# A change to a kernel

A Trainium2 kernel in raw Bass. Each change is traced through the code before it is run; then its result is given, and at the end why.

## The inputs

From the reference program:

~~~python
kernel_name = 'mk_xattn_ffn_d1_seqx_r2_2a2aad'
~~~

The reference program's inputs, by name, type and shape:

~~~text
x: float32 [4, 2048, 512]
ctx_1024: float32 [4, 128, 512]
mask_BxS2_bf1: bool [4, 128]
L0_xattn_Wq: float32 [512, 1024]
L0_xattn_bq: float32 [1024]
L0_xattn_Wk: float32 [512, 1024]
L0_xattn_bk: float32 [1024]
L0_xattn_Wv: float32 [512, 1024]
L0_xattn_bv: float32 [1024]
L0_xattn_Wo: float32 [1024, 512]
L0_xattn_bo: float32 [512]
L0_ffn_W_r: float32 [512, 512]
L0_ffn_W_k: float32 [512, 512]
L0_ffn_W_v: float32 [512, 512]
L0_ffn_mu_r: float32 [512]
L0_ffn_mu_k: float32 [512]
~~~

## The kernel

This version passes the check below. Parts that the changes do not touch are left out, as marked.

~~~python
import numpy as np
import concourse.bass as bass
from concourse import mybir
from contextlib import ExitStack
F32, F32R, U8 = mybir.dt.float32, mybir.dt.float32r, mybir.dt.uint8
ALU, ACT, AX = mybir.AluOpType, mybir.ActivationFunctionType, mybir.AxisListType
P = 128
B, S, D = 4, 2048, 512
KEYS, HEADS, DH = 128, 16, 64
HD = HEADS * DH
DC = D // P
PAIRS = HEADS // 2
TOK = 256
TT = TOK // P
TPB = S // TOK
TILES = B * TPB
# ... lines 17 to 22 left out
ONE = 1
# ... lines 24 to 27 left out
def norm_stages(nc, t):
# ... lines 29 to 32 left out
    st = small[:, 0:6, :].rearrange("p a b -> p (a b)").rearrange("p (j s) -> p j s", j=TT)
    mv = small[:, 6:8, :]
    ve, y0, ya, rstd, nmr = (small[:, i, :] for i in range(8, 13))
    def statistics(dve, n):
        dve.wait_ge(xa_in, 16 * n + 16)
        for j in range(TT):
            nc.vector.bn_stats(st[:, j, :], xa[:, j, :]).then_inc(stats, 1)
        dve.drain()
        for j in range(TT):
            nc.vector.bn_aggr(mv[:, j, :], st[:, j, :]).then_inc(stats, 1)
        dve.wait_ge(stats, 2 * TT * n + 2 * TT)
        nc.vector.tensor_scalar(ve, mv[:, :, 1], EPS, None, ALU.add).then_inc(var_ready, 1)
# ... lines 45 to 49 left out
    def rstd_newton(dve, n):
        dve.wait_ge(ln_y0, 2 * n + 2)
        dve.wait_ge(xn_ready, TT * n)
# ... lines 53 to 56 left out
        nc.vector.tensor_scalar(ya, ya, -0.5, 1.5, ALU.mult, ALU.add).then_inc(newton, 1)
# ... lines 58 to 68 left out
def part1(nc, t, d):
    with ExitStack() as ctx:
# ... lines 71 to 77 left out
        ctxn = sb("ctxn", [P, B, D])
        c_h, c_l = sb("c_h", [P, DC, B * KEYS], F32R), sb("c_l", [P, DC, B * KEYS], F32R)
        kout_h, kout_l = sb("kout_h", [P, 4, B * KEYS], F32R), sb("kout_l", [P, 4, B * KEYS], F32R)
# ... lines 81 to 85 left out
        mask8 = sb("mask8", [P, B, KEYS], U8)
        mask = kout_h[:, 3, :].bitcast(F32).rearrange("p (b k) -> p b k", b=B)
        sel = kout_l[:, 3, :].bitcast(F32).rearrange("p (b k) -> p b k", b=B)
        diag, ranked = (v32[:, i, :].rearrange("p (b k) -> p b k", b=B) for i in range(2))
        of_batch = sb("of_batch", [P, 4, B])
# ... lines 91 to 93 left out
        small_in, mask_in, ctx_in = sem("small_in"), sem("mask_in"), sem("ctx_in")
        raw_in = [sem(f"raw_in{i}") for i in range(3)]
        w_hi, wlo_pool, wlo_dve = sem("w_hi"), sem("wlo_pool"), sem("wlo_dve")
        dve_step = sem("p1_dve_step")
        sel_ready = sem("sel_ready")
        ctx_t, c_hi, c_lo = sem("ctx_t"), sem("c_hi"), sem("c_lo")
        k_mm, k_hi, k_lo = sem("k_mm"), sem("k_hi"), sem("k_lo")
        v_mm, v_f, v_hi, v_lo = sem("v_mm"), sem("v_f"), sem("v_hi"), sem("v_lo")
        kv_out = [sem(f"kv_out{i}") for i in range(4)]
        statistics, rsqrt_seed, rstd_newton, normalise = norm_stages(nc, t)
        jobs = []
        for w, th, tl in ((d["Wk"], wk_h, wk_l), (d["Wv"], wv_h, wv_l), (d["Wq"], t["wq_h"], t["wq_l"])):
            v = w.rearrange("(c p) n -> p c n", p=P)
            for i in range(2):
                n = slice(512 * i, 512 * i + 512)
                jobs.append((v[:, :, n], th[:, :, n], tl[:, :, n]))
        v = d["Wo"].rearrange("(c p) n -> p c n", p=P)
        jobs += [(v[:, 4 * i:4 * i + 4, :], t["wo_h"][:, 4 * i:4 * i + 4, :], t["wo_l"][:, 4 * i:4 * i + 4, :]) for i in range(2)]
        def raw_ready(eng, i):
            eng.wait_ge(raw_in[i % 3], 16 * (i // 3 + 1))
        with nc.Block() as block:
            @block.sync
            def _(sp):
                sp.dma_start(mask8[:, :, :], d["mask"].partition_broadcast(P)).then_inc(mask_in, 16)
                sp.dma_start(ident[:, :], d["ident"]).then_inc(mask_in, 16)
                sp.dma_start(ramp[:, :], d["ramp"]).then_inc(mask_in, 16)
                sp.dma_start(ramp_col[:, :], d["ramp_col"]).then_inc(mask_in, 16)
                sp.dma_start(ctxn[:, :, :], d["ctx"].rearrange("b k d -> k b d")).then_inc(ctx_in, 16)
                sp.wait_ge(filled, 2)
                for i, m in enumerate((kout_h, kout_l)):
                    sp.dma_start(d["fill"][i:i + 1, :], m[0:1, 0:2, :].bitcast(F32).rearrange("p a n -> p (a n)")).then_inc(fill_out, 16)
                x_t = d["x"].rearrange("(n j p) d -> n p j d", p=P, j=TT)
                for i, (src, _, _) in enumerate(jobs):
                    if i >= 3:
                        sp.wait_ge(wlo_pool, i - 2)
                        sp.wait_ge(wlo_dve, i - 2)
                    sp.dma_start(raw[i % 3], src).then_inc(raw_in[i % 3], 16)
                    if i == 1:
                        sp.dma_start(bk_col[:, :], d["bk"].rearrange("(c p) -> p c", p=P), allow_slow_non_contiguous=True).then_inc(small_in, 16)
                        sp.dma_start(t["bq_col"][:, :], d["bq"].rearrange("(c p) -> p c", p=P), allow_slow_non_contiguous=True).then_inc(small_in, 16)
                        sp.dma_start(t["bo_row"][:, :], d["bo"].partition_broadcast(P)).then_inc(small_in, 16)
                    if i == 4:
                        sp.wait_ge(ctx_t, DC)
                        sp.dma_start(bv_row, d["bv"].partition_broadcast(P)).then_inc(bv_in, 16)
                    if i == 2:
                        sp.dma_start(t["xa"], x_t[0]).then_inc(t["xa_in"], 16)
                sp.wait_ge(t["xn_ready"], TT)
                sp.dma_start(t["xa"], x_t[1]).then_inc(t["xa_in"], 16)
                sp.wait_ge(small_in, 48)
            @block.scalar
            def _(act):
                nc.scalar.preload_act_table_set("natural_log_exp_and_others")
# ... lines 146 to 163 stand in the diff
                    nc.scalar.activation(c_h[:, c, :], ps[4 + c][:, :], ACT.Identity).then_inc(c_hi, 1)
                weight_hi(1)
                rsqrt_seed(act, 0)
                weight_hi(2)
                for j in range(TT):
                    normalise(act, 0, j)
                act.wait_ge(small_in, 48)
                act.wait_ge(fill_out, 32)
                for c in range(PAIRS):
                    act.wait_ge(k_mm, c + 1)
                    if c >= 4:
                        act.wait_ge(kv_out[c % 4], 32)
                    nc.scalar.activation(kout_h[:, c % 4, :], ps[c % 4][:, :], ACT.Identity,
                                         bias=bk_col[:, c:c + 1]).then_inc(k_hi, 1)
                    if c:
                        store_keys(c - 1)
                    if c in (1, 4, 6):
                        weight_hi({1: 3, 4: 4, 6: 5}[c])
                store_keys(PAIRS - 1)
                for i in range(2 * B):
                    act.wait_ge(v_f, i + 1)
                    act.wait_ge(kv_out[i % 4], 32 * (PAIRS // 4 + i // 4))
                    nc.scalar.activation(kout_h[:, i % 4, :], v32[:, i % 2, :], ACT.Identity).then_inc(v_hi, 1)
                    if i:
                        store_values(i - 1)
                    if i in (1, 3):
                        weight_hi(6 + i // 2)
                store_values(2 * B - 1)
                for i in range(4):
                    act.wait_ge(kv_out[i], 32 * (PAIRS + 2 * B) // 4)
            @block.gpsimd
            def _(pool):
                nc.gpsimd.memset(kout_h[:, 0:2, :].bitcast(F32), 0.0).then_inc(filled, 1)
                nc.gpsimd.memset(kout_l[:, 0:2, :].bitcast(F32), 1.0).then_inc(filled, 1)
                for i, (_, th, tl) in enumerate(jobs):
                    pool.wait_ge(w_hi, i + 1)
                    nc.gpsimd.tensor_tensor(tl[:, 0:2, :], raw[i % 3][:, 0:2, :], th[:, 0:2, :], ALU.subtract).then_inc(wlo_pool, 1)
            @block.vector
            def _(dve):
                steps = [0]
                def chained(ins):
                    steps[0] += 1
                    ins.then_inc(dve_step, 1)
                    dve.wait_ge(dve_step, steps[0])
                bcast = lambda x: x.unsqueeze(1).broadcast_to([P, B, KEYS])
                dve.wait_ge(mask_in, 64)
                chained(nc.vector.tensor_copy(mask[:, :, :], mask8[:, :, :]))
                chained(nc.vector.tensor_tensor(diag[:, :, :], mask[:, :, :], bcast(ident[:, :]), ALU.mult))
                chained(nc.vector.tensor_tensor(ranked[:, :, :], mask[:, :, :], bcast(ramp[:, :]), ALU.mult))
                chained(nc.vector.tensor_reduce(best[:, :], ranked[:, :, :], axis=AX.X, op=ALU.max))
                chained(nc.vector.tensor_reduce(mcol[:, :], diag[:, :, :], axis=AX.X, op=ALU.add))
                chained(nc.vector.tensor_scalar(first[:, :], best[:, :], ramp_col[:, 0:1], None, ALU.is_equal))
                chained(nc.vector.tensor_tensor(first[:, :], first[:, :], mcol[:, :], ALU.mult))
                chained(nc.vector.tensor_scalar(nfirst[:, :], first[:, :], -1.0, None, ALU.mult))
                for b in range(B):
                    chained(nc.vector.tensor_scalar(ranked[:, b, :], mask[:, b, :], nfirst[:, b:b + 1], first[:, b:b + 1], ALU.mult, ALU.add))
                nc.vector.tensor_tensor(sel[:, :, :], ranked[:, :, :], diag[:, :, :], ALU.add).then_inc(sel_ready, 1)
# ... lines 221 to 236 left out
                for c in range(PAIRS):
                    dve.wait_ge(k_hi, c + 1)
                    if c >= 4:
                        dve.wait_ge(kv_out[c % 4], 32)
                    nc.vector.scalar_tensor_tensor(kout_l[:, c % 4, :], ps[c % 4][:, :], bk_col[:, c:c + 1],
                                                   kout_h[:, c % 4, :], ALU.add, ALU.subtract).then_inc(k_lo, 1)
                    if c in (2, 5, 7):
                        weight_lo(3 + c // 3)
                def value_lo(i):
                    dve.wait_ge(v_hi, i + 1)
                    nc.vector.tensor_tensor(kout_l[:, i % 4, :], v32[:, i % 2, :], kout_h[:, i % 4, :], ALU.subtract).then_inc(v_lo, 1)
                dve.wait_ge(bv_in, 16)
                for i in range(2 * B):
                    half = i // B
                    dve.wait_ge(v_mm, i + 1)
                    if i >= 2:
                        dve.wait_ge(v_lo, i - 1)
                    nc.vector.tensor_tensor(v32[:, i % 2, :], ps[i % 4][:, :], bv_row[:, half * 512:half * 512 + 512], ALU.add).then_inc(v_f, 1)
# ... lines 255 to 258 left out
                value_lo(2 * B - 1)
            @block.tensor
            def _(pe):
                pe.wait_ge(ctx_in, 16)
                pe.wait_ge(sel_ready, 1)
                for c in range(DC):
                    for b in range(B):
# ... lines 266 to 269 left out
                for c in range(PAIRS):
# ... lines 271 to 273 left out
                    if c >= 4:
                        pe.wait_ge(k_lo, c - 3)
# ... lines 276 to 279 left out
                for i in range(2 * B):
                    half, b = i // B, i % B
                    n, key = slice(half * 512, half * 512 + 512), slice(b * KEYS, (b + 1) * KEYS)
                    if b == 0:
                        pe.wait_ge(wlo_pool, 3 + half)
                        pe.wait_ge(wlo_dve, 3 + half)
                    if i < 4:
                        pe.wait_ge(k_lo, PAIRS - 3 + i)
# ... lines 288 to 293 left out
def part2(nc, t, d):
    with ExitStack() as ctx:
# ... lines 296 to 318 left out
        nmax, nmax_t = sb("nmax", [P, TT, HEADS]), sb("nmax_t", [PAIRS, 2, TOK], F32R)
        xr = sb("xr", [P, TT, D])
# ... lines 321 to 323 left out
        pq, px, py = [bank("pq0"), bank("pq1")], [bank("px0"), bank("px1")], [bank("py0"), bank("py1")]
# ... lines 325 to 328 left out
        xr_in, m_in, x1_out = sem("xr_in"), sem("m_in"), sem("x1_out")
# ... lines 330 to 334 left out
        oh_done, ol_done, xb_done = sem("oh_done"), sem("ol_done"), sem("xb_done")
        y_mm, y_read, x1_done = sem("y_mm"), sem("y_read"), sem("x1_done")
        AHEAD = 2
        x_t = d["x"].rearrange("(n j p) d -> n p j d", p=P, j=TT)
        x1_t = d["x1"].rearrange("(n j p) d -> n p j d", p=P, j=TT)
        def steps(eng, step):
            step(0, 0, 0, first=True, opens=True)
            with eng.Fori(0, B - 1) as b:
# ... lines 343 to 347 left out
            with eng.Fori(0, (TPB - 4) // 2) as i:
                step(i * 2 + (B - 1) * TPB + 1, B - 1, 1)
                step(i * 2 + (B - 1) * TPB + 2, B - 1, 0)
            step(TILES - 3, B - 1, 1, third_next=False)
            step(TILES - 2, B - 1, 0, third_next=False, after_next=False)
            step(TILES - 1, B - 1, 1, third_next=False, after_next=False, next_tile=False)
# ... lines 354 to 358 left out
        HALF = [slice(0, PAIRS // 2), slice(PAIRS // 2, PAIRS)]
        with nc.Block() as block:
            @block.sync
            def _(sp):
                def key_slice(part, b, r, half):
                    return d[part][r, HALF[half], bass.ts(b, KEYS)]
                def load_kg(b, half):
                    for h in range(2):
                        r = slice(h * DH, (h + 1) * DH)
                        sp.dma_start(kg[r, HALF[half], h, :].bitcast(F32), key_slice("k_h", b, r, half)).then_inc(kg_in[half], 16)
                def load_k(b, half):
                    for h in range(2):
                        r, p = slice(h * DH, (h + 1) * DH), HALF[half]
                        sp.dma_start(kz_h[r, p, h, :].bitcast(F32), key_slice("k_h", b, r, half)).then_inc(k_in[half], 16)
                        sp.dma_start(kz_l[r, p, h, :].bitcast(F32), key_slice("k_l", b, r, half)).then_inc(k_in[half], 16)
                        sp.dma_start(kb[0:DH, p, h, :].bitcast(F32), key_slice("k_h", b, r, half)).then_inc(k_in[half], 16)
                def load_v(b, half):
                    for part, to in (("v_h", v1_h), ("v_l", vz_l)):
                        src = d[part][:, bass.ts(b, 1), :].rearrange("p o (c h e) -> p (o c) h e", h=2, e=DH)
                        for h in range(2):
                            sp.dma_start(to[:, HALF[half], h, h * DH:(h + 1) * DH].bitcast(F32),
                                         src[:, HALF[half], h, :]).then_inc(v_in[half], 16)
                def load_x(n, to, s):
                    sp.dma_start(to[:, :, :], x_t[n]).then_inc(s, 16)
                def max_row(n, half):
                    sp.wait_ge(maxt_done, 2 * n + half + 1)
                    sp.dma_start(q_l[DH:DH + 1, half * PAIRS:(half + 1) * PAIRS, :].bitcast(F32),
                                 nmax_t[:, half, :].bitcast(F32)).then_inc(m_in, 16)
                sp.dma_start(mb[:, 0:1], t["mask_bias"][:, 0:1]).then_inc(mb_in[0], 16)
                for half in range(2):
                    load_kg(0, half)
# ... lines 390 to 393 left out
                for half in HALF:
                    sp.dma_start(kb[DH:DH + 1, half, :, :].bitcast(F32),
                                 d["fill"][1:2, :].rearrange("o (c h k) -> o c h k", c=PAIRS // 2, h=2)).then_inc(const_in, 16)
                for half in range(2):
                    load_k(0, half)
                for half in range(2):
                    load_v(0, half)
                sp.wait_ge(xn_ready, 2 * TT)
                load_x(2, xa, xa_in)
                max_row(0, 0)
                def store(R):
                    sp.wait_ge(x1_done, TT * R + TT + ONE)
                    sp.dma_start(x1_t[R], xr[:, :, :]).then_inc(x1_out, 16)
                def step(T, b, odd, switch=False, opens=False, third_next=True, after_next=True, next_tile=True, first=False):
                    if opens:
                        sp.wait_ge(exp_done, PAIRS * T + AHEAD)
                        sp.dma_start(mb[:, 1:2], t["mask_bias"][:, bass.ts(b, 1)]).then_inc(mb_in[1], 16)
                    if switch:
                        sp.wait_ge(g_mm, PAIRS * T + PAIRS // 2)
                        load_kg(b + 1, 0)
                    if not first:
                        sp.wait_ge(x1_out, T * 16)
                        load_x(T - 1, xr, xr_in)
                    max_row(T, 1)
                    if switch:
                        sp.wait_ge(g_mm, PAIRS * T + PAIRS)
                        load_kg(b + 1, 1)
                    if third_next:
                        sp.wait_ge(xn_ready, TT * T + 3 * TT)
                        load_x(T + 3, xa, xa_in)
                    if not next_tile:
                        sp.wait_ge(g_mm, PAIRS * TILES)
                        sp.wait_ge(q_mm, PAIRS * TILES)
                        sp.wait_ge(xt_done, 2 * TILES)
                        x1_first = d["x1"].rearrange("(n j p) d -> n p j d", p=P, j=T3)[0]
                        sp.dma_start(t["rows"][:, :, :], x1_first).then_inc(next_in, 16)
                        for i, w in enumerate(("W_k", "W_r", "W_v")):
                            sp.dma_start(t["wraw"][:, i, :].rearrange("p (c n) -> p c n", c=DC),
                                         d[w].rearrange("(c p) n -> p c n", p=P)).then_inc(next_in, 16)
                    if switch:
                        sp.wait_ge(s_mm, PAIRS * T + PAIRS // 2)
                        load_k(b + 1, 0)
                        sp.dma_start(mb[:, 0:1], t["mask_bias"][:, bass.ts(b + 1, 1)]).then_inc(mb_in[0], 16)
                        sp.wait_ge(pv_mm, PAIRS * T + PAIRS // 2 + AHEAD)
                        load_v(b + 1, 0)
                    if next_tile:
                        max_row(T + 1, 0)
                    if switch:
                        sp.wait_ge(s_mm, PAIRS * T + PAIRS)
                        load_k(b + 1, 1)
                    if not first:
                        store(T - 1)
                    if switch:
                        sp.wait_ge(pv_mm, PAIRS * T + PAIRS + AHEAD)
                        load_v(b + 1, 1)
# ... lines 449 to 456 stand in the diff
                def transposes(n, k, bank=pg):
                    if k == 0:
                        pe.wait_ge(xn_ready, TT * n + TT)
                    for c in (2 * k, 2 * k + 1):
                        for j in range(TT):
                            at = (c % 2) * TOK + j * P
                            last = nc.tensor.transpose(bank[:, at:at + P], xn[:, j, c * P:(c + 1) * P], ident[:, :])
                    last.then_inc(xt_done, 1)
                def query(n, p, odd):
                    if p == 0:
                        pe.wait_ge(xl_done, 2 * n + 2)
                    if not (type(n) is int and n == 0 and p < 2):
                        pe.wait_ge(ql_done, PAIRS * n + p - 1)
                    w = slice(p * P, (p + 1) * P)
                    for k in range(DC):
                        last = split_passes(nc, pq[p % 2][:, 0:TOK], t["wq_h"][:, k, w], t["wq_l"][:, k, w],
                                            x_h[:, odd, k, :], x_l[:, odd, k, :], k == 0, k == DC - 1)
                    last.then_inc(q_mm, 1)
                def guard(n, p, batches=None):
                    if batches is not None and p % (PAIRS // 2) == 0:
                        pe.wait_ge(kg_in[p // (PAIRS // 2)], 16 * KG * batches)
                    pe.wait_ge(max_done, PAIRS * n + p)
                    pe.wait_ge(qh_done, PAIRS * n + p + 1)
                    for j in range(TT):
                        last = nc.tensor.matmul(pg[:, j * TOK:(j + 1) * TOK], q_h[:, p, j * P:(j + 1) * P],
                                                kg[:, p, :, :].rearrange("p h k -> p (h k)"), start=True, stop=True)
                    last.then_inc(g_mm, 1)
                def max_transpose(n, half, bank=pg):
                    for j in range(TT):
                        last = nc.tensor.transpose(bank[0:PAIRS, j * P:(j + 1) * P],
                                                   nmax[:, j, half * PAIRS:(half + 1) * PAIRS], ident[:, :])
                    last.then_inc(maxt_mm, 1)
                def scores(T, p, b):
                    if p % (PAIRS // 2) == 0:
                        half = p // (PAIRS // 2)
                        pe.wait_ge(m_in, 32 * T + 16 * half + 16)
                        pe.wait_ge(k_in[half], 16 * KK * b + 16 * KK)
                    pe.wait_ge(exp_done, PAIRS * T + p + AHEAD)
                    for h in range(2):
                        out = psc[:, h * TOK:(h + 1) * TOK]
                        nc.tensor.matmul(out, kz_h[:, p, h, :], q_h[:, p, :], start=True, stop=False)
                        nc.tensor.matmul(out, kz_l[:, p, h, :], q_h[:, p, :], start=False, stop=False)
                        last = nc.tensor.matmul(out, kb[:, p, h, :], q_l[:, 2 * p + h, :], start=False, stop=True)
                    last.then_inc(s_mm, 1)
                def values(T, p, b):
                    if p % (PAIRS // 2) == 0:
                        pe.wait_ge(v_in[p // (PAIRS // 2)], 16 * VV * b + 16 * VV)
                    pe.wait_ge(o_done, PAIRS * T + p - 2 + 1 + AHEAD)
                    pe.wait_ge(el_done, PAIRS * T + p + 1)
                    for h in range(2):
                        out, col = px[p % 2][:, h * TOK:(h + 1) * TOK], slice(h * TOK, (h + 1) * TOK)
                        last = split_passes(nc, out, v1_h[:, p, h, :], vz_l[:, p, h, :],
                                            e_h[:, p % 2, col], e_l[:, p % 2, col], True, True)
                    last.then_inc(pv_mm, 1)
                def output(R, c):
                    if c == 0:
                        pe.wait_ge(y_read, TT * R + ONE)
                    pe.wait_ge(ol_done, PAIRS * R + c + 1 + AHEAD)
                    for j in range(TT):
                        w = slice(j * P, (j + 1) * P)
                        last = split_passes(nc, py[j][:, :], o_h[:, c, w], o_l[:, c, w],
                                            t["wo_h"][:, c, :], t["wo_l"][:, c, :], c == 0, c == PAIRS - 1)
                        if c == PAIRS - 1:
                            last.then_inc(y_mm, 1)
# ... lines 521 to 537 left out
                for k in range(2):
                    transposes(0, k, py[k])
# ... lines 540 to 573 left out
                values(TILES - 1, PAIRS - 1, None)
                for c in range(PAIRS):
                    output(TILES - 1, c)
            @block.scalar
            def _(act):
                nc.scalar.preload_act_table_set("natural_log_exp_and_others")
                act.sem_inc(exp_done, AHEAD)
                act.sem_inc(inv0_done, ONE)
                def x_hi(n, k, odd, bank=pg):
                    if not (type(n) is int and n < 3):
                        act.wait_ge(x1_done, TT * (n - 3) + ONE)
# ... lines 585 to 593 left out
                def max_hi(n, half, bank=pg):
                    act.wait_ge(maxt_mm, 2 * n + half + 1)
                    nc.scalar.activation(nmax_t[:, half, :], bank[0:PAIRS, 0:TOK], ACT.Identity).then_inc(maxt_done, 1)
# ... lines 597 to 604 left out
                def sum_inverse_seed(T, p):
                    act.wait_ge(inv0_done, PAIRS * T + p + ONE)
                    act.wait_ge(pv_mm, PAIRS * T + p + 1 + AHEAD)
                    nc.scalar.activation(lnz[DH:P, :], px[p % 2][DH:P, 0:TOK], ACT.Ln)
                    nc.scalar.activation(lnz[0:DH, :], px[p % 2][0:DH, TOK:2 * TOK], ACT.Ln).then_inc(lnz_done, 1)
                    act.wait_ge(lnz_done, PAIRS * T + p + 1)
                    act.wait_ge(o_done, PAIRS * T + p - 2 + 1 + AHEAD)
                    nc.scalar.activation(inv0[:, p % 2, :], lnz[:, :], ACT.Exp, scale=-1.0).then_inc(inv0_done, 1)
                def o_hi(T, p):
                    act.wait_ge(o_done, PAIRS * T + p + 1 + AHEAD)
                    nc.scalar.activation(o_h[:, p, :], o32[:, p % 2, :], ACT.Identity).then_inc(oh_done, 1)
                def y_copy(R, last=False):
                    act.wait_ge(x1_done, TT * R + ONE)
                    act.wait_ge(xl_done, 2 * TILES if last else 2 * R + 8)
                    for j in range(TT):
                        act.wait_ge(y_mm, TT * R + j + 1)
                        nc.scalar.activation(stage[:, j, :], py[j][:, :], ACT.Identity).then_inc(y_read, 1)
                for k in range(2):
                    x_hi(0, k, 0, py[k])
                for p in range(PAIRS):
                    q_hi(0, p)
                    if p == 0:
                        rsqrt_seed(act, 1)
                    if p == 1:
                        normalise(act, 1, 0)
                        normalise(act, 1, 1)
                    if p in (4, 5):
                        x_hi(1, p - 4, 1, px[p - 4])
                max_hi(0, 0, psc)
                rsqrt_seed(act, 2)
                def step(T, b, odd, switch=False, opens=False, third_next=True, after_next=True, next_tile=True, first=False):
                    for p in range(PAIRS):
                        for at in behind(T, p, 2, first):
                            sum_inverse_seed(*at)
                        exponentials(T, p, b, 0 if opens else 1)
                        if p == 1:
                            max_hi(T, 1)
                        if p == 5 and next_tile:
                            max_hi(T + 1, 0)
                        if after_next and p in (4, 6):
                            x_hi(T + 2, p // 2 - 2, odd)
                        if p == PAIRS - 1 and not first:
                            y_copy(T - 1, not after_next)
                        if third_next and p == PAIRS - 1:
                            rsqrt_seed(act, T + 3)
                        if next_tile:
                            q_hi(T + 1, p)
                        for at in behind(T, p, 3, first):
                            o_hi(*at)
                        if after_next and p in (1, 2):
                            normalise(act, T + 2, p - 1)
                steps(act, step)
                for p in (PAIRS - 2, PAIRS - 1):
# ... lines 658 to 664 stand in the diff
                def e_lo(T, p):
                    pool.wait_ge(exp_done, PAIRS * T + p + 1 + AHEAD)
                    nc.gpsimd.tensor_tensor(e_l[:, p % 2, :], e32[:, p % 2, :], e_h[:, p % 2, :], ALU.subtract).then_inc(el_done, 1)
                def o_lo(T, p):
                    pool.wait_ge(oh_done, PAIRS * T + p + 1)
                    nc.gpsimd.tensor_tensor(o_l[:, p, :], o32[:, p % 2, :], o_h[:, p, :], ALU.subtract).then_inc(ol_done, 1)
                def x_lo(n, k, odd):
                    pool.wait_ge(xh_done, 2 * n + k + 1)
                    nc.gpsimd.tensor_tensor(x_l[:, odd, 2 * k:2 * k + 2, :].rearrange("p c n -> p (c n)"), stage[:, k, :],
                                            x_h[:, odd, 2 * k:2 * k + 2, :].rearrange("p c n -> p (c n)"), ALU.subtract).then_inc(xl_done, 1)
                def residual(R):
                    pool.wait_ge(xb_done, R + 1)
                    for j in range(TT):
                        pool.wait_ge(y_read, TT * R + j + 1 + ONE)
                        nc.gpsimd.tensor_tensor(xr[:, j, :], stage[:, j, :], xr[:, j, :], ALU.add).then_inc(x1_done, 1)
                def add_bo(R):
                    pool.wait_ge(xr_in, 16 * R + 16)
                    nc.gpsimd.tensor_tensor(xr[:, :, :], xr[:, :, :], t["bo_row"][:, :].unsqueeze(1).broadcast_to([P, TT, D]),
                                            ALU.add).then_inc(xb_done, 1)
                x_lo(0, 0, 0)
                x_lo(0, 1, 0)
                for m, value in ((v1_h, 1.0), (vz_l, 0.0)):
                    nc.gpsimd.memset(m[:, :, 0, DH:P].bitcast(F32), value)
                    nc.gpsimd.memset(m[:, :, 1, 0:DH].bitcast(F32), value).then_inc(v_set, 1)
                x_lo(1, 0, 1)
                x_lo(1, 1, 1)
                def step(T, b, odd, switch=False, opens=False, third_next=True, after_next=True, next_tile=True, first=False):
                    for p in range(PAIRS):
                        e_lo(T, p)
                        for at in behind(T, p, 3, first):
                            o_lo(*at)
                        if after_next and p in (4, 6):
                            x_lo(T + 2, (p - 4) // 2, odd)
                        if p == 3 and not first:
                            add_bo(T - 1)
                        if p == PAIRS - 1 and not first:
                            residual(T - 1)
                steps(pool, step)
# ... lines 703 to 709 stand in the diff
                nc.vector.memset(kg[DH:P, :, 0, :].bitcast(F32), 0.0).then_inc(kg_set, 1)
                dve.sem_inc(pv_mm, AHEAD)
                dve.sem_inc(o_done, AHEAD)
                dve.sem_inc(x1_done, ONE)
                dve.sem_inc(y_read, ONE)
                dve.sem_inc(x1_out, 16)
                def q_lo(n, p):
                    dve.wait_ge(qh_done, PAIRS * n + p + 1)
                    for h in range(2):
                        r = slice(h * DH, (h + 1) * DH)
                        last = nc.vector.scalar_tensor_tensor(q_l[0:DH, 2 * p + h, :], pq[p % 2][r, 0:TOK],
                                                              t["bq_col"][r, p:p + 1], q_h[r, p, :], ALU.add, ALU.subtract)
                    last.then_inc(ql_done, 1)
                def maxima(n, p):
                    dve.wait_ge(g_mm, PAIRS * n + p + 1)
                    nc.vector.tensor_reduce(nmax[:, :, 2 * p:2 * p + 2],
                                            pg[:, :].rearrange("p (j h k) -> p j h k", j=TT, h=2),
                                            axis=AX.X, op=ALU.max, negate=True).then_inc(max_done, 1)
                def divide(T, p):
                    g = PAIRS * T + p
                    dve.wait_ge(inv0_done, g + 1 + ONE)
                    dve.wait_ge(ol_done, g - 2 + 1 + AHEAD)
                    nc.vector.tensor_tensor(res0[DH:P, :], px[p % 2][DH:P, 0:TOK], inv0[DH:P, p % 2, :], ALU.mult)
                    nc.vector.tensor_tensor(res0[0:DH, :], px[p % 2][0:DH, TOK:2 * TOK], inv0[0:DH, p % 2, :], ALU.mult).then_inc(norm_step, 1)
                    dve.wait_ge(norm_step, 2 * g + 1)
                    nc.vector.scalar_tensor_tensor(ninv[:, :], res0[:, :], 2.0, inv0[:, p % 2, :],
                                                   ALU.subtract, ALU.mult).then_inc(norm_step, 1)
                    dve.wait_ge(norm_step, 2 * g + 2)
                    nc.vector.scalar_tensor_tensor(o32[0:DH, p % 2, :], px[p % 2][0:DH, 0:TOK], -1.0, ninv[DH:P, :],
                                                   ALU.mult, ALU.mult)
                    nc.vector.scalar_tensor_tensor(o32[DH:P, p % 2, :], px[p % 2][DH:P, TOK:2 * TOK], -1.0, ninv[0:DH, :],
                                                   ALU.mult, ALU.mult).then_inc(o_done, 1)
                statistics(dve, 1)
                for p in range(PAIRS):
                    if p == 1:
                        rstd_newton(dve, 1)
                    q_lo(0, p)
                    if p:
                        maxima(0, p - 1)
                statistics(dve, 2)
                def step(T, b, odd, switch=False, opens=False, third_next=True, after_next=True, next_tile=True, first=False):
                    for p in range(PAIRS):
                        if p == 0:
                            maxima(T, PAIRS - 1)
                        for at in behind(T, p, 2, first):
                            divide(*at)
                        if next_tile:
                            q_lo(T + 1, p)
                        if p and next_tile:
                            maxima(T + 1, p - 1)
                        if third_next and p == 6:
                            statistics(dve, T + 3)
                        if after_next and p == 0:
                            rstd_newton(dve, T + 2)
# ... lines 764 to 769 stand in the diff
            return ctx.enter_context(nc.sbuf_tensor(name, shape, dt))
        def sem(name):
            return ctx.enter_context(nc.semaphore(name))
        def bank(name):
            return ctx.enter_context(nc.psum_tensor(name, [P, 512], F32))
        W = ("W_k", "W_r", "W_v")
        w_h = {w: sb(f"{w}_h", [P, DC, D], F32R) for w in W}
        w_l = {w: sb(f"{w}_l", [P, DC, D], F32R) for w in W}
        wraw = t["wraw"][:, :, :].rearrange("p w (c n) -> p w c n", c=DC)
        ident = t["ident"]
        mu = {"r": sb("mu_r", [P, DC]), "k": sb("mu_k", [P, DC])}
        st, mv = sb("st3", [P, T3, 6]), sb("mv3", [P, T3, 2])
        ve, y0, ya, rstd, nmr, power = (sb(n, [P, T3]) for n in ("ve3", "y3", "ya3", "rstd3", "nmr3", "power"))
        x1 = [t["rows"]] + [sb(f"x1_{i}", [P, T3, D]) for i in range(1, TPB3)]
        xn = sb("xn3", [P, T3, D])
        xt = sb("xt", [P, DC, 1 + N3])
        dx = sb("dx", [P, DC, N3])
        mix = sb("mix", [P, 2, N3])
        m_h = {"r": sb("mr_h", [P, DC, N3], F32R), "k": sb("mk_h", [P, DC, N3], F32R)}
        m_l = {"r": sb("mr_l", [P, DC, N3], F32R), "k": sb("mk_l", [P, DC, N3], F32R)}
        rl, a32 = sb("rl", [P, 2, N3]), sb("a32", [P, 2, N3])
        a_h, a_l = sb("a_h", [P, DC, N3], F32R), sb("a_l", [P, DC, N3], F32R)
        gate = sb("gate", [P, T3, D])
        res = sb("res", [P, T3, D])
        pt, pk, pr = [bank("pt0"), bank("pt1")], [bank("pk0"), bank("pk1")], [bank(f"pr{i}") for i in range(4)]
        wbanks = pk + pr + pr + pt
        mu_in = sem("mu_in")
        wt_mm, wh_done, wl_done = sem("wt_mm"), sem("wh_done"), sem("wl_done")
        stats, var_ready, y0_done, newton, rstd_done, power_set = (sem(n) for n in (
            "stats3", "var3_ready", "y03_done", "newton3", "rstd3_done", "power_set"))
        x1_in = [sem(f"x1_in{i}") for i in range(TPB3)]
        xn_done, xt_mm, xt_cp, carry, dx_done = sem("xn3_done"), sem("xt_mm"), sem("xt_cp"), sem("carry"), sem("dx_done")
        mix_done, mh_done, ml_done = sem("mix_done"), sem("mh_done"), sem("ml_done")
        k_mm, rl_done, ah_done, a32_done, al_done = sem("k3_mm"), sem("rl_done"), sem("ah_done"), sem("a32_done"), sem("al_done")
        r_mm, gate_done, v_mm, gv_done, res_done, out_st = sem("r3_mm"), sem("gate_done"), sem("v3_mm"), sem("gv_done"), sem("res_done"), sem("out_st")
        x1_t = d["x1"].rearrange("(n j p) d -> n p j d", p=P, j=T3)
        out_t = d["out"].rearrange("(n j p) d -> n p j d", p=P, j=T3)
        LAST = B * TPB3 - 1
        def steps(eng, step):
            with eng.Fori(0, B - 1) as b:
                for i in range(TPB3):
                    step(b * TPB3 + i, i)
            for i in range(TPB3):
                step((B - 1) * TPB3 + i, i)
        with nc.Block() as block:
            @block.sync
            def _(sp):
                sp.dma_start(mu["r"][:, :], d["mu_r"].rearrange("(c p) -> p c", p=P), allow_slow_non_contiguous=True).then_inc(mu_in, 16)
                sp.dma_start(mu["k"][:, :], d["mu_k"].rearrange("(c p) -> p c", p=P), allow_slow_non_contiguous=True).then_inc(mu_in, 16)
                for i in (1, 2):
                    sp.dma_start(x1[i][:, :, :], x1_t[i]).then_inc(x1_in[i], 16)
                def step(n, i):
                    if not (type(n) is int and n + 3 > LAST):
                        sp.wait_ge(res_done, n * T3 + ONE)
                        sp.dma_start(x1[(i + 3) % TPB3][:, :, :], x1_t[n + 3]).then_inc(x1_in[(i + 3) % TPB3], 16)
                    sp.wait_ge(res_done, n * T3 + T3 + ONE)
# ... lines 826 to 829 left out
            def _(pe):
# ... lines 831 to 856 left out
                def step(n, i):
# ... lines 858 to 866 left out
                    for j in range(T3):
                        if j == 0:
                            pe.wait_ge(gv_done, T3 * n + ONE)
# ... lines 870 to 872 left out
                        w = slice(j * P, (j + 1) * P)
# ... lines 874 to 879 left out
                    for j in range(T3):
# ... lines 881 to 883 left out
                        w = slice(j * P, (j + 1) * P)
# ... lines 885 to 890 left out
            def _(act):
# ... lines 892 to 907 left out
                def mix_hi(n, which):
                    name = "kr"[which]
                    for c in range(DC):
                        at = 2 * DC * n + DC * which + c
                        act.wait_ge(mix_done, at + 1)
# ... lines 913 to 943 left out
            def _(pool):
# ... lines 945 to 957 left out
                def step(n, i):
# ... lines 959 to 962 left out
                    for j in range(T3):
                        pool.wait_ge(gv_done, T3 * n + j + 1 + ONE)
                        nc.gpsimd.tensor_tensor(res[:, j, :], res[:, j, :], x1[i][:, j, :], ALU.add).then_inc(res_done, 1)
                steps(pool, step)
            @block.vector
            def _(dve):
                dve.sem_inc(al_done, 2)
                dve.sem_inc(res_done, ONE)
                dve.sem_inc(gv_done, ONE)
                dve.sem_inc(out_st, 16)
                dve.sem_inc(x1_in[0], 16)
                def statistics(n, buf):
# ... lines 975 to 982 left out
                    nc.vector.tensor_scalar(ve[:, :], mv[:, :, 1], EPS, None, ALU.add).then_inc(var_ready, 1)
                def rstd_newton(n):
# ... lines 985 to 989 left out
                    nc.vector.tensor_scalar(ya[:, :], ya[:, :], -0.5, 1.5, ALU.mult, ALU.add).then_inc(newton, 1)
# ... lines 991 to 1009 left out
                def mixes(n, which):
# ... lines 1011 to 1015 left out
                    def lo(c):
                        at = 2 * DC * n + DC * which + c
                        dve.wait_ge(mh_done, at + 1)
                        nc.vector.tensor_tensor(m_l[name][:, c, :], mix[:, c % 2, :], m_h[name][:, c, :], ALU.subtract).then_inc(ml_done, 1)
                    for c in range(DC):
                        if which == 0:
                            dve.wait_ge(dx_done, DC * n + c + 1)
                        if c >= 2:
                            lo(c - 2)
                        if not (type(n) is int and n == 0 and which == 0 and c < 2):
                            dve.wait_ge(ml_done, 2 * DC * n + DC * which + c - 1)
                        nc.vector.scalar_tensor_tensor(mix[:, c % 2, :], dx[:, c, :], mu[name][:, c:c + 1], xt[:, c, 0:N3],
                                                       ALU.mult, ALU.add).then_inc(mix_done, 1)
                    lo(DC - 2)
                    lo(DC - 1)
# ... lines 1031 to 1060 left out
def build(nc, x, ctx, mask, Wq, bq, Wk, bk, Wv, bv, Wo, bo, W_r, W_k, W_v, mu_r, mu_k, ident, ramp, ramp_col, out):
# ... lines 1062 to 1064 left out
    d["x1"] = nc.dram_tensor("x1_scratch", [B * S, D], F32).ap()
    d["fill"] = nc.dram_tensor("fill_scratch", [2, 2 * 512], F32).ap()
    for n in ("k_h", "k_l"):
        d[n] = nc.dram_tensor(f"{n}_scratch", [P, PAIRS, B * KEYS], F32).ap()
    for n in ("v_h", "v_l"):
        d[n] = nc.dram_tensor(f"{n}_scratch", [P, B, HD], F32).ap()
    with ExitStack() as c:
        def sb(name, shape, dt=F32):
            return c.enter_context(nc.sbuf_tensor(name, shape, dt))
        t = dict(ident=sb("ident", [P, P]), rows=sb("rows", [P, T3, D]),
                 small=sb("small", [P, 14, TT]))
        t["wraw_at"] = -(-nc.sbuf_base // 32) * 32
        t["wraw"] = sb("wraw", [P, 3, DC * D])
        t["xa"], t["xn"] = t["rows"][:, 0:TT, :], t["rows"][:, TT:2 * TT, :]
        for n in ("xa_in", "xt_done", "stats", "var_ready", "ln_y0", "newton", "rstd_step", "rstd_ready", "xn_ready"):
            t[n] = c.enter_context(nc.semaphore(n))
        with ExitStack() as c2:
            def sb2(name, shape, dt=F32):
                return c2.enter_context(nc.sbuf_tensor(name, shape, dt))
            t.update(wq_h=sb2("wq_h", [P, DC, HD], F32R), wq_l=sb2("wq_l", [P, DC, HD], F32R),
                     wo_h=sb2("wo_h", [P, PAIRS, D], F32R), wo_l=sb2("wo_l", [P, PAIRS, D], F32R),
                     bq_col=sb2("bq_col", [P, PAIRS]), bo_row=sb2("bo_row", [P, D]), mask_bias=sb2("mask_bias", [P, B]))
# ... lines 1087 to 1091 left out
def kernel(**inputs):
# ... lines 1093 to 1102 left out
    args.append(nc.dram_tensor("out_0_dram", (B, S, D), F32, kind="ExternalOutput").ap())
# ... lines 1104 to 1106 left out
~~~

## The check

Each version is built for the chip and then run in the instruction-level simulator with its race detector on. The run must end, and the outputs must be finite and agree with the reference within bounds. A version can fail by a data race, a semaphore race, a deadlock, NaN or inf, wrong values, a read of memory that it has not written, or a refusal by the build. The simulator fills memory that was never written with NaN and refuses most reads of bytes that still belong to an earlier tile.

## Change 1, to the kernel above

~~~diff
--- before.py
+++ after.py
@@ -146,18 +146,16 @@
                 def weight_hi(i):
                     raw_ready(act, i)
                     nc.scalar.activation(jobs[i][1], raw[i % 3], ACT.Identity).then_inc(w_hi, 1)
-                def store(parts, at_h, at_l, i, hi, lo):
+                def store(to_h, to_l, i, hi, lo):
                     act.wait_ge(lo, i + 1)
                     act.wait_ge(hi, i + 1)
-                    act.dma_start(parts[0][at_h], kout_h[:, i % 4, :].bitcast(F32)).then_inc(kv_out[i % 4], 16)
-                    act.dma_start(parts[1][at_l], kout_l[:, i % 4, :].bitcast(F32)).then_inc(kv_out[i % 4], 16)
+                    act.dma_start(to_h, kout_h[:, i % 4, :].bitcast(F32)).then_inc(kv_out[i % 4], 16)
+                    act.dma_start(to_l, kout_l[:, i % 4, :].bitcast(F32)).then_inc(kv_out[i % 4], 16)
                 def store_keys(c):
-                    at = (slice(None), c, slice(None))
-                    store((d["k_h"], d["k_l"]), at, at, c, k_hi, k_lo)
+                    store(d["k_h"][:, c, :], d["k_l"][:, c, :], c, k_hi, k_lo)
                 def store_values(i):
-                    half, b = i // B, i % B
-                    at = (slice(None), b, slice(half * 512, half * 512 + 512))
-                    store((d["v_h"], d["v_l"]), at, at, i, v_hi, v_lo)
+                    b, n = i % B, slice(i // B * 512, i // B * 512 + 512)
+                    store(d["v_h"][:, b, n], d["v_l"][:, b, n], i, v_hi, v_lo)
                 weight_hi(0)
                 for c in range(DC):
                     act.wait_ge(ctx_t, c + 1)
@@ -449,8 +447,10 @@
                 steps(sp, step)
                 sp.wait_ge(x1_out, TILES * 16)
                 load_x(TILES - 1, xr, xr_in)
-                store(TILES - 1)
-                sp.wait_ge(x1_out, TILES * 16 + 16)
+                for j in range(TT):
+                    sp.wait_ge(x1_done, TT * (TILES - 1) + j + 1 + ONE)
+                    sp.dma_start(x1_t[TILES - 1][:, j, :], xr[:, j, :]).then_inc(x1_out, 16)
+                sp.wait_ge(x1_out, TILES * 16 + 32)
                 sp.wait_ge(next_in, 64)
             @block.tensor
             def _(pe):
@@ -658,7 +658,6 @@
                     sum_inverse_seed(TILES - 1, p)
                     o_hi(TILES - 1, p - 1)
                 o_hi(TILES - 1, PAIRS - 1)
-                y_copy(TILES - 1, True)
             @block.gpsimd
             def _(pool):
                 pool.sem_inc(ol_done, AHEAD)
@@ -703,7 +702,6 @@
                 for p in range(PAIRS - 3, PAIRS):
                     o_lo(TILES - 1, p)
                 add_bo(TILES - 1)
-                residual(TILES - 1)
             @block.vector
             def _(dve):
                 nc.vector.memset(kg[0:DH, :, 1, :].bitcast(F32), 0.0)
@@ -764,6 +762,10 @@
                 steps(dve, step)
                 divide(TILES - 1, PAIRS - 2)
                 divide(TILES - 1, PAIRS - 1)
+                dve.wait_ge(xb_done, TILES)
+                for j in range(TT):
+                    dve.wait_ge(y_mm, TT * (TILES - 1) + j + 1)
+                    nc.vector.tensor_tensor(xr[:, j, :], py[j][:, :], xr[:, j, :], ALU.add).then_inc(x1_done, 1)
 def part3(nc, t, d):
     with ExitStack() as ctx:
         def sb(name, shape, dt=F32):
~~~

### Trace

1. The hunks in order:
   - Part 1, `store`, `store_keys`, `store_values`: the DRAM slices are now formed by the callers. Touches `k_h`, `k_l`, `v_h`, `v_l`, `kout_h`, `kout_l`, `kv_out`.
   - Part 2, sync tail: `store(TILES - 1)` becomes two DMAs, one per `j`. Touches `xr`, `x1_t`, `x1_done`, `x1_out`; the last wait grows from +16 to +32.
   - Part 2, scalar tail: `y_copy(TILES - 1, True)` is removed. Touches `stage`, `py`, `y_read`, with waits on `x1_done`, `xl_done`, `y_mm`.
   - Part 2, gpsimd tail: `residual(TILES - 1)` is removed. Touches `stage`, `xr`, `x1_done`, with waits on `xb_done`, `y_read`.
   - Part 2, vector tail: a new wait on `xb_done`, waits on `y_mm`, and two adds of `py[j]` into `xr[:, j, :]` that increment `x1_done`.

2. Part 1 slices. `d["k_h"][:, c, :]` on [128, 8, 512] gives [128, 512], the same as the old tuple index `(slice(None), c, slice(None))`. For values, `n = slice(i // B * 512, i // B * 512 + 512)` parses as (i//4)*512: i=0 gives 0:512 with b=0; i=3 gives 0:512 with b=3; i=4 gives 512:1024 with b=0; i=7 gives 512:1024 with b=3. The old `half, b` gave the same. Argument order is `(to_h, to_l, i, hi, lo)` and both callers pass `k_hi, k_lo` and `v_hi, v_lo` in that order. The slot `i % 4` and the two increments of 16 per store are untouched, so the waits of 32 per slot still add up. This hunk is neutral.

3. Count of `x1_done`. TT=2, TILES=4*8=32. It starts with `dve.sem_inc(x1_done, ONE)`, so 1. Pool `step` calls `residual(T - 1)` for T=1..31, that is R=0..30, two increments each: 62, total 63. The first DVE add brings 64, the second 65. Sync waits for `TT * (TILES - 1) + j + 1 + ONE`: 62+0+1+1=64, then 65. Each wait names exactly the add whose row block it stores. No deadlock from this count.

4. Does the change of incrementing engine on `x1_done` let a wrong increment satisfy a wait? Sync's wait of 64 could go wrong only if DVE incremented before Pool's 63 was complete. DVE stands behind `dve.wait_ge(xb_done, TILES)`. The 32nd `xb_done` comes from `add_bo(31)`, which waits `xr_in` at 16*31+16=512. The 32nd load of `xr` is issued after `sp.wait_ge(x1_out, TILES * 16)`, and that total includes `store(30)`, which waited `x1_done` at 2*30+2+1=63. So Pool's last increment is behind a semaphore chain to DVE's first. The two DVE increments sit on one strict-FIFO engine, and each is attached to its own instruction. The Scalar waits: `x_hi(31)` asks 57 and the last remaining `y_copy(30)` asks 61; `residual(30)` waits the `y_read` that `y_copy(30)` raises, so those waits precede the last Pool increments. No semaphore race here.

5. Count of `x1_out`. The seed is 16. Stores R=0..30 add 31*16=496, total 512 = `TILES * 16`, which the sync tail waits for before reloading `xr`. Two further DMAs add 32: 544. The final wait is 32*16+32=544. The Trainium skill's DMA page warns that two DMAs sharing one semaphore can meet an intermediate threshold by mixed engine increments. Here the only wait after both are issued is for the full sum, so no partial count is used. That closes it, and part 3 reads `x1` only after both row blocks have landed.

6. Who writes `xr` before the adds? `load_x(31, xr, xr_in)` fills it, `add_bo(31)` adds the bias over the whole [128, 2, 512] tile, and its completion raises `xb_done` to 32. `add_bo` runs for R=0..30 at p==3 of steps 1..31, then once in the tail, which is kept: 32 in all. So DVE reads loaded and biased data. It writes `xr[:, 0, :]` and `xr[:, 1, :]`, which are disjoint; the DMA of block 0 may run while DVE writes block 1, but the bytes differ. In place, each add reads and writes the same pattern element by element, with a PSUM operand that excludes a two-port mode. No SBUF race is found.

7. PSUM. `output(31, c)` writes `py[0]` then `py[1]` for c=0..7; at c=7 the last pass into `py[0]` increments `y_mm` and then the last into `py[1]`. Values: after tile 30 it is 62; DVE waits 63 for j=0 and 64 for j=1. While DVE reads `py[0]`, PE can still write `py[1]`, a different tensor of [P, 512] F32, a full 2 KiB bank. The PSUM page forbids two engines in one bank and quadrant at once; this never happens, because no matmul into `py[0]` follows its increment. Does a Scalar reader remain? `y_copy(30)` reads `py`, but `output(31, 0)` waits `y_read` at 62+1=63, and the seed plus 31*2 gives 63, so Scalar has finished both banks. No bank conflict.

8. Removed waits. `y_read` now stops at 63. Its printed waiters are `output(R, 0)`, whose maximum is 63, and `residual(R)`, whose largest remaining is R=30: 61 and 1 and ONE gives j=0: 60+0+1+1=62, j=1: 63. Both reached. The `xl_done` wait in `y_copy` protected `stage`, which the tail no longer writes. So neither removed block takes away a wait that other code depends on.

9. Could the tail cycle? DVE waits on `xb_done` only after `divide(31, 6)` and `divide(31, 7)`. Those feed `o_done`, Scalar's `o_hi`, Pool's `o_lo`, PE's `output(31, c)` and `y_mm`. Pool reaches `add_bo(31)` after its three `o_lo` calls, and those need only Scalar work that needs earlier DVE work. Sync's load needs `store(30)`, which needs `residual(30)` inside the Pool loop. Nothing before these points waits on the new adds. Sync's earlier `next_in` block asks `g_mm`, `q_mm` and `xt_done`, and none of them depends on the tail. No cycle.

10. Legality and values. `tensor_tensor` on VectorE has one PSUM input and one SBUF input, within the one-PSUM-input rule of the PSUM page; partitions start at 0 in every operand; output is F32 SBUF of [128, 512]. `xr`, `py`, `xb_done`, `y_mm` are all part 2 locals in scope of the closure. The old path copied `py` through Identity into `stage` and then added in fp32; the new one adds the PSUM value directly, so values agree at fp32. `x1_t[TILES - 1][:, j, :]` is [128, 512], matching `xr[:, j, :]`.

11. Overwriting of neighbours: the early load into `t["rows"]` and `t["wraw"]` runs beside the tail as before; `xr` is an own `sb("xr", [P, TT, D])` whose placement lines are left out, but earlier code already held live data in `xr` at that time, so the new access adds no longer lifetime.

12. Weighing: no fault found. The riskiest access is DVE's read-modify-write of `xr` fed from `py`, closed by `dve.wait_ge(xb_done, TILES)` and the `y_mm` wait of 63 and 64, with the store closed by the `x1_done` waits of 64 and 65. The forecast is a pass, with the left-out lines as the remaining doubt.

Verdict before the run: it passes the check (chance of passing: 93 in 100).

### Result

The version passed the check.

## Why change 1 passed

A near version deadlocked:

~~~text
DeadlockException: Deadlock detected!
simulate(): machine quiescent with 5 timeline(s) still parked — deadlock:
  The program has branches, so an instruction said to be still to come may never run.
  Core 0: SP is stuck at I-1064 (DMACopy, kernel.py:406): x1_done (Sem174) is 63 and must be >= 65. Everything found on this core that adds to it has run; DVE I-7615 (EventSemaphore, just before kernel.py:39) is the last in program order.
[cut]
~~~

From that version to this one:

~~~diff
--- before.py
+++ after.py
@@ -147,16 +147,14 @@
                     raw_ready(act, i)
                     nc.scalar.activation(jobs[i][1], raw[i % 3], ACT.Identity).then_inc(w_hi, 1)
-                def store(parts, at_h, at_l, i, hi, lo):
+                def store(to_h, to_l, i, hi, lo):
                     act.wait_ge(lo, i + 1)
                     act.wait_ge(hi, i + 1)
-                    act.dma_start(parts[0][at_h], kout_h[:, i % 4, :].bitcast(F32)).then_inc(kv_out[i % 4], 16)
-                    act.dma_start(parts[1][at_l], kout_l[:, i % 4, :].bitcast(F32)).then_inc(kv_out[i % 4], 16)
+                    act.dma_start(to_h, kout_h[:, i % 4, :].bitcast(F32)).then_inc(kv_out[i % 4], 16)
+                    act.dma_start(to_l, kout_l[:, i % 4, :].bitcast(F32)).then_inc(kv_out[i % 4], 16)
                 def store_keys(c):
-                    at = (slice(None), c, slice(None))
-                    store((d["k_h"], d["k_l"]), at, at, c, k_hi, k_lo)
+                    store(d["k_h"][:, c, :], d["k_l"][:, c, :], c, k_hi, k_lo)
                 def store_values(i):
-                    half, b = i // B, i % B
-                    at = (slice(None), b, slice(half * 512, half * 512 + 512))
-                    store((d["v_h"], d["v_l"]), at, at, i, v_hi, v_lo)
+                    b, n = i % B, slice(i // B * 512, i // B * 512 + 512)
+                    store(d["v_h"][:, b, n], d["v_l"][:, b, n], i, v_hi, v_lo)
                 weight_hi(0)
                 for c in range(DC):
@@ -450,6 +448,8 @@
                 sp.wait_ge(x1_out, TILES * 16)
                 load_x(TILES - 1, xr, xr_in)
-                store(TILES - 1)
-                sp.wait_ge(x1_out, TILES * 16 + 16)
+                for j in range(TT):
+                    sp.wait_ge(x1_done, TT * (TILES - 1) + j + 1 + ONE)
+                    sp.dma_start(x1_t[TILES - 1][:, j, :], xr[:, j, :]).then_inc(x1_out, 16)
+                sp.wait_ge(x1_out, TILES * 16 + 32)
                 sp.wait_ge(next_in, 64)
             @block.tensor
@@ -763,4 +763,8 @@
                 divide(TILES - 1, PAIRS - 2)
                 divide(TILES - 1, PAIRS - 1)
+                dve.wait_ge(xb_done, TILES)
+                for j in range(TT):
+                    dve.wait_ge(y_mm, TT * (TILES - 1) + j + 1)
+                    nc.vector.tensor_tensor(xr[:, j, :], py[j][:, :], xr[:, j, :], ALU.add).then_inc(x1_done, 1)
 def part3(nc, t, d):
     with ExitStack() as ctx:
~~~

The last tile lost two producers: the removed `y_copy(TILES - 1, True)` and `residual(TILES - 1)`. The code's rule is that every `x1_done` threshold needs its increments. The seed `dve.sem_inc(x1_done, ONE)` gives 1, and `residual` for R=0..30 adds 31*2=62, so 63. The new vector adds, `tensor_tensor(xr[:, j, :], py[j][:, :], xr[:, j, :], ALU.add).then_inc(x1_done, 1)`, bring 64 and 65. The split stores wait for exactly those values.

The near version lacks these adds while it keeps `store(TILES - 1)`, whose wait is 2*31+2+1=65. Its message says SP has `x1_done` 63 and needs 65, with everything that adds to it already run. That is the missing pair.

The data order holds too. `dve.wait_ge(xb_done, TILES)` follows `add_bo(31)`, the 32nd, which follows the last `xr` load. The `y_mm` waits of 63 and 64 follow the last matmul into each `py` bank. The final `x1_out` wait of 544 equals 16+496+32, a full sum, as the Trainium skill's DMA page requires.

On a chip. No chip run of this version is shown, and a pass in the simulator leaves that open.

The trace in hindsight. The forecast was right. Step 3 decided it, with 63 before the tail and 64 and 65 from the adds; steps 4 to 7 closed order, data and banks. One slip: step 8 says "61 and 1 and ONE" for R=30, but `TT * R` is 60; its sums 62 and 63 are correct and the seed plus 62 increments reaches 63. The pass settles the tail cycle of step 9 and the counts for the simulator. Step 11 rests on left-out placement lines, and the loop trips of step 3 partly on left-out lines of `steps`, which the message's 63 confirms.

To carry over. When the last tile's final work moves to another engine, recount the semaphore its store waits for: seed plus loop increments plus the new producer must reach the threshold, and the new producer must wait for both of its inputs.
